# A change to a kernel

A Trainium2 kernel in raw Bass. Each change is traced through the code before it is run; then its result is given, and at the end why.

## The inputs

From the reference program:

~~~python
kernel_name = 'mk_gps_d2_gnn_r16_f355c3'
~~~

The reference program's inputs, by name, type and shape:

~~~text
x: float32 [625, 768]
src: int32 [10000]
dst: int32 [10000]
edge_type_3: int32 [10000]
node_type_3: int32 [625]
L0_gnn_node_emb: float32 [3, 128]
L0_gnn_w_rel1: float32 [3, 896, 896]
L0_gnn_w_root1: float32 [896, 896]
L0_gnn_b1: float32 [896]
L0_gnn_w_rel2: float32 [3, 896, 768]
L0_gnn_w_root2: float32 [896, 768]
L0_gnn_b2: float32 [768]
L0_gnn_w_rel3: float32 [3, 768, 768]
L0_gnn_w_root3: float32 [768, 768]
L0_gnn_b3: float32 [768]
L0_mix_W_qkv: float32 [768, 2304]
L0_mix_b_qkv: float32 [2304]
L0_mix_W_proj: float32 [768, 768]
L0_mix_b_proj: float32 [768]
L0_mix_random_features: float32 [256, 64]
L0_ffn_w_fc: float32 [192, 768]
L0_ffn_b_fc: float32 [192]
L0_ffn_w_proj: float32 [768, 192]
L0_ffn_b_proj: float32 [768]
L0_ffn_alpha_e: float32 [3]
L0_ffn_alpha_r: float32 [3]
L1_gnn_W: float32 [768, 768]
L1_gnn_b: float32 [768]
L1_mix_W_qkv: float32 [768, 2304]
L1_mix_W_proj: float32 [768, 768]
L1_mix_b_proj: float32 [768]
L1_mix_gamma: float32 [768]
L1_mix_beta: float32 [768]
L1_mix_random_features: float32 [256, 64]
L1_ffn_Wg_s: float32 [1, 768, 1536]
L1_ffn_Wu_s: float32 [1, 768, 1536]
L1_ffn_Wd_s: float32 [1, 1536, 768]
L1_ffn_Wg_r: float32 [8, 768, 1536]
L1_ffn_Wu_r: float32 [8, 768, 1536]
L1_ffn_Wd_r: float32 [8, 1536, 768]
L1_ffn_W_router: float32 [768, 8]
L1_ffn_expert_bias: float32 [8]
~~~

## The kernel

This version passes the check below. Parts that the changes do not touch are left out, as marked.

~~~python
from contextlib import ExitStack
import numpy as np
import concourse.bass as bass
from concourse import mybir
F32 = mybir.dt.float32
F32R = mybir.dt.float32r
BF16 = mybir.dt.bfloat16
F16 = mybir.dt.float16
I32 = mybir.dt.int32
U32 = mybir.dt.uint32
ALU = mybir.AluOpType
ACT = mybir.ActivationFunctionType
AX = mybir.AxisListType
P = 128
NODES = 625
TT = (NODES + P - 1) // P
TS = [min(P, NODES - P * t) for t in range(TT)]
ROWS = [(t, 0, P) for t in range(TT - 1)] + [(TT - 1, 0, 112), (TT - 1, 112, TS[TT - 1])]
HN = 314
NT = 2 * HN
D = 768
KD = D // P
# ... lines 23 to 26 left out
EP = 125
ET = EDGES // EP
RELS = 3
# ... lines 30 to 36 left out
EXPERTS = 8
# ... lines 38 to 40 left out
RING_SLOTS = 2
# ... lines 42 to 54 left out
class Stream:
# ... lines 56 to 60 left out
    def split(self, n):
        return self.ring.lo_done, self.base + n + 1
    def views(self, n):
        kt, cols, _ = self.chunks[n]
        slot = (self.base + n) % RING_SLOTS
        return [b[:, slot, 0:kt * cols].rearrange("p (k c) -> p k c", c=cols) for b in (self.ring.hi, self.ring.lo)]
def load_chunk(sp, st, n):
# ... lines 68 to 72 left out
    for c0, c1, src in parts:
        sp.dma_start(dst[:, :, c0:c1], src).then_inc(ring.loaded[g % RING_SLOTS], 16)
# ... lines 75 to 103 left out
V_CHUNK = (0, 1, 3)
# ... lines 105 to 125 left out
def split_product(pe, out, lhs, rhs, first, last):
    for i, (a, b) in enumerate(((0, 0), (0, 1), (1, 0))):
        mm = pe.matmul(out, lhs[a], rhs[b], start=(first and i == 0), stop=(last and i == 2))
    return mm
# ... lines 130 to 167 left out
def phase_attend(k, name, second, rf=None):
    FUNC = ACT.Exp if second else ACT.Relu
    KV_SCALE = 1.0 / MF if second else 1.0 / (DH * MF)
    with ExitStack() as ctx:
        k.begin(ctx)
        st = k.streams[name]
# ... lines 174 to 244 left out
        def _(pe):
            def values(c):
                pe.wait_ge(*st.split(V_CHUNK[c]))
                wh = st.views(V_CHUNK[c])
# ... lines 249 to 257 left out
            def project_unit(p, u):
# ... lines 259 to 262 left out
                if u == 0:
                    pe.wait_ge(*st.split(n))
# ... lines 265 to 296 left out
            def features_q(p):
                for m in range(4):
# ... lines 299 to 312 left out
                    pair = query_pair(m)
# ... lines 314 to 499 left out
        def _(dve):
# ... lines 501 to 534 left out
            def qk_low(p, a, heads=(0, 1)):
                for hd in heads:
                    dve.wait_ge(s["qk_hi"], 2 * qk_count(p, a) - 1 + hd)
                    src, hi = qk_pair[a][own(hd), :, 0:HN], halves(qk[own(hd), a, hd, :].bitcast(F32))
# ... lines 539 to 566 left out
            for p in range(PAIRS):
# ... lines 568 to 588 left out
                for m in range(4):
# ... lines 590 to 593 left out
                    else:
                        ins = dve.scalar_tensor_tensor(halves(phiq[:, m, 1, :]), query_pair(m)[:, :, 0:HN], 0.0, halves(hi),
# ... lines 596 to 626 left out
                for n, hd in enumerate((1, 0) if not second else ()):
                    at_part = halves(at_f[own(hd), p, :])
                    dve.wait_ge(s["at_out"], 2 * p + n + 1)
                    dve.tensor_tensor(at_part, num_pair(hd)[own(hd), :, 0:HN], at_part, ALU.add).then_inc(s["num_f"], 1)
                if second:
# ... lines 632 to 638 stand in the diff
INVERSE_AT = (0, 1, 2, 3, 6, 7)
def phase_project(k, name, src, dst, edge_type, node_emb, node_type):
    flat = k.psum[:].rearrange("p b n -> p (b n)")
    with ExitStack() as ctx:
        k.begin(ctx)
        st = k.streams[name]
        at = k.gnn[:, RELS * TT * NT:(RELS * TT + 2 * KD) * NT].rearrange("p (j a n) -> p j a n", j=KD, a=2)
# ... lines 646 to 651 left out
        over = k.sb("count_over", [P, 2], F32R)
        checks = k.sb("count_checks", [P, TT + 5], F32)
        iota = k.sb("iota", [P, SW], F16)
        src_hot = k.sb("src_hot", [EP, RECOUNT, SW], BF16)
        dst_hot = k.sb("dst_hot", [EP, RECOUNT, NT], BF16)
# ... lines 657 to 659 left out
        cuts = np.cumsum([0, RELS * ET, 2 * RELS * ET, ET, RELS * ET, STEPS, SW, NT, NT]).tolist()
        part = [slice(a, b) for a, b in zip(cuts, cuts[1:])]
        edges_i = spare[0:EP, part[0]].bitcast(I32).rearrange("p (i n) -> p i n", n=ET)
        ends = spare[0:EP, part[1]].rearrange("p (a r n) -> p a r n", a=2, r=RELS)
        kind = spare[0:EP, part[2]]
        weight = spare[0:EP, part[3]].rearrange("p (r n) -> p r n", n=ET)
        keep = spare[:, part[4]]
# ... lines 667 to 669 left out
        s = signals(k, name, (
            "chain", "t_hi", "t_lo", "proj_mm", "proj_out", "raw_loaded0", "raw_loaded1", "ones_f", "ones_r",
            "shift_made", "quot", "upper", "quot2", "low", "top_digit", "decoded", "over_made", "check_mm", "steps_made",
            "edges_loaded", "emb_loaded", "types_loaded", "iota_made", "own_made", "emb_zero", "emb_hi",
            "hot", "tile_mm", "added"))
        raw_loaded = (s["raw_loaded0"], s["raw_loaded1"])
        st.freed.update({c: (s["proj_mm"], TT * (c + 1)) for c in range(3)})
# ... lines 677 to 683 stand in the diff
        def _(sp):
            def raw_tile(t):
                if t >= 2:
                    sp.wait_ge(s["decoded"], t - 1)
                else:
# ... lines 689 to 694 left out
            sp.wait_ge(s["t_lo"], KD)
            sp.dma_start(type_i, node_type.partition_broadcast(P)).then_inc(s["types_loaded"], 16)
            for i, e in enumerate((src, dst, edge_type)):
                sp.dma_start(edges_i[:, i, :], e.rearrange("(p j) -> p j", p=EP)).then_inc(s["edges_loaded"], 16)
# ... lines 699 to 703 left out
        def _(pool):
            k.clear_last(pool)
            pool.iota(own[:], [[0, 1]], base=0, channel_multiplier=1,
                      allow_small_or_imprecise_dtypes=True).then_inc(s["own_made"], 1)
            pool.wait_ge(s["t_lo"], KD)
            pool.iota(iota_i, [[1, SW]], base=0, channel_multiplier=0).then_inc(s["iota_made"], 1)
        @block.tensor
        def _(pe):
            def check():
                pe.wait_ge(s["ones_r"], 1)
                pe.wait_ge(s["decoded"], TT)
                for r in range(RELS):
                    for u in range(TT):
                        for h in range(2):
# ... lines 718 to 752 stand in the diff
                act.activation(at[:, t, 0, :], at_f[:, t, :], ACT.Copy).then_inc(s["t_hi"], 1)
            ring_high(act, st, 1)
            act.wait_ge(s["ones_f"], 1)
            act.activation(k.ones[:], quot[:, 0, 0:P], ACT.Copy).then_inc(s["ones_r"], 1)
            act.wait_ge(s["shift_made"], 1)
# ... lines 758 to 777 left out
        def _(dve):
# ... lines 779 to 785 left out
            def digits(t):
                up = upper[:, t % 2, :]
                dve.wait_ge(s["upper"], t + 1)
                dve.scalar_tensor_tensor(k.C[:, 0, t, :], up, -float(BASE), raw[:, t % 2, :], ALU.mult, ALU.add)\
                    .then_inc(s["low"], 1)
                dve.wait_ge(s["quot2"], t + 1)
                dve.tensor_scalar(k.C[:, 2, t, :], quot2[:, t % 2, :], TO_INT, -TO_INT, ALU.add, ALU.add)\
                    .then_inc(s["top_digit"], 1)
                dve.wait_ge(s["top_digit"], t + 1)
                dve.tensor_reduce(checks[:, t:t + 1], k.C[:, 2, t, :].bitcast(F32), AX.X, ALU.max)
                dve.scalar_tensor_tensor(k.C[:, 1, t, :], k.C[:, 2, t, :].bitcast(F32), -float(BASE), up,
# ... lines 797 to 802 left out
            def largest():
                dve.wait_ge(s["decoded"], TT)
                link(dve.tensor_reduce(checks[:, TT:TT + 1], checks[:, 0:TT], AX.X, ALU.max))
                dve.tensor_scalar(over[:], checks[:, TT:TT + 1].broadcast_to([P, 2]), float(BASE), None, ALU.is_ge)\
                    .then_inc(s["over_made"], 1)
            def type_rows():
# ... lines 809 to 815 left out
                dve.tensor_scalar(k.kind_rows[:, 0:NODES], type_f, own[:, 0:1], None, ALU.is_equal)
            def embedding_low():
                dve.wait_ge(s["emb_hi"], 1)
                dve.tensor_tensor(k.emb[:, 32:32 + RELS], emb_f[:], k.emb[:, 0:RELS].bitcast(F32), ALU.subtract)
            def edges_again():
                dve.wait_ge(s["iota_made"], 1)
                dve.tensor_copy(iota[:], iota_i)
# ... lines 823 to 828 stand in the diff
                link(dve.tensor_copy(kind, edges_i[:, 2, :]))
                for r in range(RELS):
                    ins = dve.tensor_scalar(weight[:, r, :], kind, float(r), None, ALU.is_equal)
                link(ins)
# ... lines 833 to 850 stand in the diff
            dve.memset(shift[:], 0.0).then_inc(s["emb_zero"], 1)
            dve.wait_ge(s["emb_zero"], 1)
            dve.memset(shift[:], -(BASE / 2 - 1) / BASE).then_inc(s["shift_made"], 1)
            for j in range(KD):
                dve.wait_ge(s["t_hi"], j + 1)
                dve.tensor_tensor(at[:, j, 1, :], at_f[:, j, :], at[:, j, 0, :].bitcast(F32), ALU.subtract)\
                    .then_inc(s["t_lo"], 1)
            ring_low(dve, st, 1)
            for i in range(3 * TT):
                c, t = i // TT, i % TT
                x = k.x[0:TS[t], t, c * 256:(c + 1) * 256]
                dve.wait_ge(s["proj_mm"], i + 1)
                dve.tensor_tensor(x, proj_bank(i)[0:TS[t], 0:256], x, ALU.add).then_inc(s["proj_out"], 1)
                if i < 2 * TT:
# ... lines 865 to 897 stand in the diff
TO_INT = 1.5 * 2 ** 23
def count_pieces():
    pieces, seen = [], set()
    for s in range(TT):
        c0 = s * NT
        while c0 < (s + 1) * NT:
            c1 = min((s + 1) * NT, (c0 // 512 + 1) * 512)
            pieces.append((s, c0, c1, c0 // 512 not in seen))
            seen.add(c0 // 512)
            c0 = c1
    return pieces
# ... lines 909 to 916 left out
WINDOW = 96
GROUP = 8
# ... lines 919 to 924 left out
def window_pieces(n):
    first, slope = window_line(n // GROUP)
    w0, pieces = first + slope * (n % GROUP), []
    for t in range(TT):
        c0, end = t * NT + max(0, w0), t * NT + min(NT, w0 + WINDOW)
        while c0 < end:
            c1 = min(end, (c0 // 512 + 1) * 512)
            pieces.append((t, c0, c1, c0 - t * NT - w0))
            c0 = c1
    return pieces
def phase_start(k, src, dst, edge_type, b_qkv, b_proj, rf):
    flat = k.psum[:].rearrange("p b n -> p (b n)")
    with ExitStack() as ctx:
        k.begin(ctx)
        xn = k.sb("n0_xn", [P, TT, D], F32)
        edges_i = k.sb("n0_edges_i", [ET, 3, EP], I32)
        edges_r = k.sb("n0_edges_r", [ET, 3, EP], F32)
        zeros = k.sb("n0_zeros", [1, 512], BF16)
        edges_f = k.sb("n0_edges_f", [EP, 3, ET], F32)
        weight = k.sb("n0_edge_weight", [EP, 1 + RELS, ET], F32)
        iota_i = k.sb("n0_iota_i", [P, SW], I32)
        iota = k.sb("n0_iota", [P, SW], F16)
        begin_i = k.sb("n0_begin_i", [EP, ET], I32)
        begin = k.sb("n0_begin", [EP, ET], F32)
        within = k.sb("n0_within", [EP, ET], F16)
        away = k.sb("n0_away", [EP, 2, SW], F16)
        minus = k.sb("n0_minus", [EP, 2, ET], F32)
        src_hot = k.sb("n0_src_hot", [EP, UNROLL, SW], BF16)
        dst_hot = k.sb("n0_dst_hot", [EP, ET, WINDOW], BF16)
        raw = k.sb("n0_raw", [P, TT * NT], F32)
        s = signals(k, "n0", (
            "x_loaded", "small_in", "edges", "consts", "ones_made", "iota_made", "chain", "var_ready", "root_ready", "xn_ready", "turned",
            "hi_done", "lo_done", "zeros_made", "edges_cast", "edges_turned", "begun", "weighed", "away", "hot", "act_hot", "strip", "tile_mm", "raw_act",
            "raw_dve"))
        block = ctx.enter_context(k.nc.Block())
        edges_t = k.banks[7][0:EP, 0:3 * ET].rearrange("p (i n) -> p i n", n=ET)
# ... lines 961 to 963 left out
        def _(sp):
            for i, e in enumerate((src, dst, edge_type)):
                sp.dma_start(edges_i[:, i, :], e.rearrange("(j p) -> j p", p=EP)).then_inc(s["edges"], 16)
# ... lines 967 to 979 left out
        def _(pool):
            pool.iota(iota_i[:], [[1, SW]], base=0, channel_multiplier=0).then_inc(s["iota_made"], 1)
            for g in range(ET // GROUP):
                first, slope = window_line(g)
                pool.iota(begin_i[:, g * GROUP:(g + 1) * GROUP], [[slope, GROUP]], base=first, channel_multiplier=0)\
# ... lines 985 to 992 left out
        def _(dve):
            link = Link(dve, s["chain"])
            def hot(n):
                if n >= UNROLL:
                    dve.wait_ge(s["tile_mm"], n - UNROLL + 1)
                dve.tensor_scalar(src_hot[:, n % UNROLL, :], iota[0:EP, :], edges_f[:, 0, n:n + 1], weight[:, 0, n:n + 1],
                                  ALU.is_equal, ALU.mult).then_inc(s["hot"], 1)
            def strips(g):
                at = slice(g * GROUP, (g + 1) * GROUP)
                columns = iota[0:EP, 0:WINDOW].rearrange("p (o w) -> p o w", o=1).broadcast_to([EP, GROUP, WINDOW])
                places = within[:, at].rearrange("p (j o) -> p j o", o=1).broadcast_to([EP, GROUP, WINDOW])
                dve.tensor_tensor(dst_hot[:, at, :], columns, places, ALU.is_equal).then_inc(s["strip"], 1)
            def low(i):
                t, j0, j1 = X_TURNS[i]
                dve.wait_ge(s["hi_done"], i + 1)
                at = slice(t * P, t * P + TS[t])
# ... lines 1009 to 1028 left out
            link(dve.scalar_tensor_tensor(weight[:, 0, :], weight[:, 3, :], float(BASE ** 2), weight[:, 0, :],
                                          ALU.mult, ALU.add))
            dve.tensor_scalar(minus[:, 1, :], weight[:, 0, :], -1.0, None, ALU.mult).then_inc(s["weighed"], 1)
            for n in range(FIRST_HOTS):
                if n % GROUP == 0:
                    strips(n // GROUP)
                if n not in ON_ACT:
                    hot(n)
# ... lines 1037 to 1044 left out
            for n in range(FIRST_HOTS, ET):
                if n % GROUP == 0:
                    strips(n // GROUP)
                if n not in ON_ACT:
                    hot(n)
# ... lines 1050 to 1052 left out
            dve.wait_ge(s["tile_mm"], ET)
            dve.tensor_copy(raw[:, RAW_CUT:TT * NT], flat[:, RAW_CUT:TT * NT]).then_inc(s["raw_dve"], 1)
        @block.scalar
        def _(act):
            def hot(n):
                i = ON_ACT.index(n)
                if n >= UNROLL:
                    act.wait_ge(s["tile_mm"], n - UNROLL + 1)
                act.activation(away[:, i % 2, :], iota[0:EP, :], ACT.Abs, bias=minus[:, 0, n:n + 1]).then_inc(s["away"], 1)
                act.wait_ge(s["away"], i + 1)
                act.activation(src_hot[:, n % UNROLL, :], away[:, i % 2, :], ACT.Relu, bias=weight[:, 0, n:n + 1],
# ... lines 1064 to 1070 left out
            for n in ON_ACT:
                if n < FIRST_HOTS:
                    hot(n)
# ... lines 1074 to 1076 left out
            for n in range(FIRST_HOTS - ACT_LEAD, ET):
                if n + ACT_LEAD in ON_ACT and n + ACT_LEAD >= FIRST_HOTS:
                    hot(n + ACT_LEAD)
# ... lines 1080 to 1082 left out
            act.wait_ge(s["tile_mm"], ET)
            act.wait_ge(s["small_in"], 64)
            for c in range(0, RAW_CUT, 1024):
                act.activation(raw[:, c:c + 1024], flat[:, c:c + 1024], ACT.Copy).then_inc(s["raw_act"], 1)
        @block.tensor
        def _(pe):
            def turn(i):
# ... lines 1090 to 1093 left out
                else:
                    pe.wait_ge(s["hot"], 1)
# ... lines 1096 to 1100 left out
            for b in range(7):
                pe.matmul(k.banks[b], zeros[:, 0:P], zeros[:], start=True, stop=False, skip_group_check=True)
# ... lines 1103 to 1107 left out
            for n in range(ET):
# ... lines 1109 to 1112 left out
                else:
                    pe.wait_ge(s["hot"], n + 1 - len([m for m in ON_ACT if m < n]))
                u = n % UNROLL
                for t, c0, c1, h0 in window_pieces(n):
                    mm = pe.matmul(flat[:, c0:c1], src_hot[:, u, t * P:(t + 1) * P], dst_hot[:, n, h0:h0 + c1 - c0],
                                   start=False, stop=n == ET - 1, skip_group_check=True)
                mm.then_inc(s["tile_mm"], 1)
                i, rest = divmod(n - TURN_AT, TURN_EVERY)
                if 0 <= i < len(X_TURNS) and rest == 0:
# ... lines 1122 to 1128 stand in the diff
    chunks = 0
    for c, (_, w) in enumerate(cuts):
        groups = [(0, 1), (2, 3)] if w == P else [(0,), (1,), (2,), (3,)]
        for group in groups:
            for i, r in enumerate(group):
# ... lines 1134 to 1144 left out
def phase_rgcn(k, name, h_in, h_out, d_in, d_out, bias, layer):
# ... lines 1146 to 1148 left out
    with ExitStack() as ctx:
        k.begin(ctx)
        st = k.streams[name]
# ... lines 1152 to 1156 left out
        s = signals(k, name, (
            "small", "chain", "y_mm", "y_hi", "y_lo", "g_mm", "g_read", "h_f", "h_hi", "h_lo",
            "sum_mm", "sum_read", "ew_zero", "ew_mm", "ew_hi", "ew_lo"))
        if layer == 0:
            pos = k.sb(f"{name}_pos", [P, HN], F32)
            cnt = k.sb(f"{name}_cnt", [P, HN], F32)
# ... lines 1163 to 1181 left out
        ends = {chunk_of[c, r][0]: (kind, c, r) for kind, c, r in jobs if kind != "G"}
        splits = {job: n + RING_SLOTS for n, job in ends.items() if n + RING_SLOTS <= len(st.chunks)}
# ... lines 1184 to 1191 left out
        def _(pool):
            k.clear_last(pool)
            if layer == 0:
                edges = k.total_dram.rearrange("p (t n) -> p t n", n=NT)
                for r in range(RELS):
                    counts = k.C[:, r, :, :].bitcast(F32)
# ... lines 1198 to 1205 left out
        def _(pe):
            def sum_counts(r):
                if r == 2:
                    pe.wait_ge(s["sum_read"], 2)
                for t in range(TT):
                    for h in range(2):
                        mm = pe.matmul(k.pair[2 + r % 2][:, h, 0:HN], k.ones[:], k.C[:, r, t, h * HN:(h + 1) * HN],
                                       start=(t == 0), stop=(t == TT - 1))
                mm.then_inc(s["sum_mm"], 1)
            def embed_products(n):
                w = st.chunks[n][1]
                pe.wait_ge(*st.split(n))
                if n >= 1:
                    pe.wait_ge(s["ew_lo"], n)
                for a, v in enumerate(st.views(n)):
                    mm = pe.matmul(k.banks[3][0:EMB_ROWS, 0:w], k.emb[:], v[:, KD, :], start=(a == 0), stop=(a == 1))
# ... lines 1222 to 1228 stand in the diff
                n, off = chunk_of[c, r]
                if kind == "Y":
                    w = width(c, r)
                    pe.wait_ge(*st.split(n))
                    wh = [v[:, :, off:off + w] for v in st.views(n)]
                    for t in range(TT):
# ... lines 1235 to 1237 left out
                        for j in range(full):
                            mm = split_product(pe, k.banks[i % 3][0:TS[t], 0:w],
                                               [h_in(j)[:, a, t * P:t * P + TS[t]] for a in range(2)],
                                               [v[:, j, :] for v in wh], j == 0, j == kt - 1)
# ... lines 1242 to 1248 left out
                        if layer == 0 and i == 4:
                            sum_counts(2)
                    continue
                for m in range(cuts[c][1] // P):
                    i = g_at[c, r] + m
                    pair = k.pair[2 + i % 2]
# ... lines 1255 to 1258 left out
                    if kind == "G":
                        v, col = y_of[c, r]
                        pe.wait_ge(s["y_lo"], TT * (v + 1))
                        for t in range(TT):
                            for a in range(2):
                                for h in range(2):
                                    mm = pe.matmul(pair[:, h, 0:HN], y[0:TS[t], v % 2, t, a, col + m * P:col + (m + 1) * P],
                                                   k.C[0:TS[t], r, t, h * HN:(h + 1) * HN],
                                                   start=(t == 0 and a == 0), stop=(t == TT - 1 and a == 1))
                    else:
                        pe.wait_ge(*st.split(n))
                        cols = slice(off + m * P, off + (m + 1) * P)
                        wh = [v[:, :, cols] for v in st.views(n)]
                        for j in range(full):
                            mm = split_product_wide(pe, pair, [v[:, j, :] for v in wh],
                                                    lambda b_, h: h_in(j)[:, b_, h * HN:(h + 1) * HN], j == 0, j == kt - 1)
                        if layer == 0:
                            pe.wait_ge(s["ew_lo"], n + 1)
                            for h in range(2):
                                mm = pe.matmul(pair[:, h, 0:HN], ew[0:TYPE_ROWS, n % 2, cols],
                                               k.kind_rows[0:TYPE_ROWS, h * HN:(h + 1) * HN], start=False, stop=True)
# ... lines 1280 to 1313 left out
                        i = 2 * c + m
                        act.wait_ge(s["h_f"], i + 1)
                        act.activation(h_out(i)[:, 0, :], acc[:, m, :], ACT.Copy).then_inc(s["h_hi"], 1)
        @block.vector
# ... lines 1318 to 1324 stand in the diff
                ins.then_inc(s["sum_read"], 1)
                dve.wait_ge(s["sum_read"], 2 * r + h + 1)
                link(dve.reciprocal(cnt[:], cnt[:]))
                link(dve.tensor_tensor(k.inv[:, r, h * HN:(h + 1) * HN], cnt[:], pos[:], ALU.mult))
# ... lines 1329 to 1338 left out
            for job in jobs:
                kind, c, r = job
                if kind == "Y":
# ... lines 1342 to 1353 left out
                    continue
                ms = cuts[c][1] // P
                for m in range(ms):
                    i = g_at[c, r] + m
                    src = k.pair[2 + i % 2][:, :, 0:HN]
# ... lines 1359 to 1387 left out
        mm = pe.transpose(banks[j // 4][:, (j % 4) * P:(j % 4) * P + TS[t]], src[0:TS[t], j * P:(j + 1) * P],
                          k.ident[0:TS[t], 0:TS[t]])
    return mm
def turned_high(act, k, t, banks):
    for bank, (j0, j1) in zip(banks, ((0, 4), (4, KD))):
        src = bank[:, 0:(j1 - j0) * P].rearrange("p (j n) -> p j n", n=P)[:, :, 0:TS[t]]
        ins = act.activation(k.xt[:, j0:j1, 0, t * P:t * P + TS[t]], src, ACT.Copy)
    return ins
def turned_low(dve, k, t, banks):
    for bank, (j0, j1) in zip(banks, ((0, 4), (4, KD))):
        src = bank[:, 0:(j1 - j0) * P].rearrange("p (j n) -> p j n", n=P)[:, :, 0:TS[t]]
        at = slice(t * P, t * P + TS[t])
        ins = dve.tensor_tensor(k.xt[:, j0:j1, 1, at], src, k.xt[:, j0:j1, 0, at].bitcast(F32), ALU.subtract)
# ... lines 1401 to 1414 left out
GELU_C = float(np.sqrt(2.0 / np.pi))
# ... lines 1416 to 1420 left out
UNITS_H = ((0, CUT, 0), (0, CUT, 1), (CUT, NT, 0), (CUT, NT, 1))
LAST_ROWS = [("R", 0), ("R", 1), ("R", 2), ("G", 0), ("G", 1), ("G", 2), ("R", 3), ("R", 4), ("G", 3), ("G", 4)]
def phase_last_layer_ffn(k, name, h_in, bias, w_fc, b_fc, w_proj, b_proj, alpha_e, alpha_r):
# ... lines 1424 to 1427 left out
    with ExitStack() as ctx:
        k.begin(ctx)
        st = k.streams[name]
# ... lines 1431 to 1444 left out
        half = k.sb(f"{name}_half", [P, 3], F32)
# ... lines 1446 to 1518 left out
        def _(pe):
# ... lines 1520 to 1545 left out
            def root_tile(c, t):
# ... lines 1547 to 1549 left out
                wh = st.views(4 * c + 3)
# ... lines 1551 to 1554 left out
            def turn_node(t):
# ... lines 1556 to 1560 left out
                if t >= 2:
                    pe.wait_ge(s["t_lo"], t - 1)
                turn_into(pe, k, xn(t), t, turn_banks(t)).then_inc(s["turned"], 1)
            def hidden(u):
                c0, c1, g = UNITS_H[u]
                pe.wait_ge(s["t_lo"], 3 if c0 == 0 else TT)
# ... lines 1567 to 1592 left out
            for t in range(TT):
                for r in range(RELS):
                    at = RELS * t + r
                    mm = pe.transpose(k.banks[7][0:TS[t], at:at + 1], k.inv[0:1, r, t * P:t * P + TS[t]], k.ident[0:1, 0:1])
            mm.then_inc(s["inv_turned"], 1)
            for n, (kind, c, r) in enumerate(body):
                if kind == "Y":
                    pe.wait_ge(*st.split(4 * c + r))
                    wh = st.views(4 * c + r)
# ... lines 1602 to 1614 left out
                else:
                    pe.wait_ge(*st.split(4 * c + 3))
# ... lines 1617 to 1620 left out
            pe.wait_ge(*st.split(4 * LAST + 3))
# ... lines 1622 to 1643 left out
        def _(act):
# ... lines 1645 to 1667 left out
            def hidden_in(u):
                c0, c1, g = UNITS_H[u]
# ... lines 1670 to 1673 left out
            def tanh(u):
                c0, c1, g = UNITS_H[u]
                act.wait_ge(s["g_in"], u + 1)
                act.activation(th[u], sq[u], ACT.Tanh, scale=GELU_C).then_inc(s["g_tanh"], 1)
            def hidden_high(u):
                c0, c1, g = UNITS_H[u]
                act.wait_ge(s["h_g"], u + 1)
                act.activation(h[0:HP, g, 0, c0:c1], hf[u], ACT.Copy).then_inc(s["h_hi"], 1)
# ... lines 1682 to 1745 left out
        def _(dve):
# ... lines 1747 to 1813 left out
            def low(t):
                dve.wait_ge(s["t_hi"], t + 1)
                turned_low(dve, k, t, turn_banks(t)).then_inc(s["t_lo"], 1)
# ... lines 1817 to 1819 left out
            def cubic(u):
                c0, c1, g = UNITS_H[u]
# ... lines 1822 to 1824 left out
            def gated(u):
                c0, c1, g = UNITS_H[u]
# ... lines 1827 to 1829 left out
            def hidden_low(u):
                c0, c1, g = UNITS_H[u]
# ... lines 1832 to 1924 left out
            scale2(1)
            for t in range(1, TT):
                low2(t)
def gnn_block(k, I):
# ... lines 1929 to 1936 stand in the diff
        k.inv = k.a[:].rearrange("p t d -> p (t d)")[:, 0:RELS * NT].rearrange("p (r n) -> p r n", r=RELS)
        k.total_dram = k.nc.dram_tensor("count_total_dram", (P, TT * NT), F32).ap()
        k.kind_rows = k.sb("types_sb", [P, NT], F32R)
        k.emb = k.sb("emb_sb", [P, EMB_ROWS], F32R)
        phase_project(k, "p0", I["src"], I["dst"], I["edge_type_3"], I["L0_gnn_node_emb"], I["node_type_3"])
        hb = k.gnn[:, RELS * TT * NT:].rearrange("p (j a n) -> p j a n", j=K1, a=2)
# ... lines 1943 to 1949 left out
def phase_mix_out(k, name, b_proj, gamma, beta, x_src, bias, router, shared):
    UNITS = 3 * TT
    BANKS = 6
    with ExitStack() as ctx:
        k.begin(ctx)
        st = k.streams[name]
        at = k.sb(f"{name}_at", [P, KD, 2, NT], F32R)
# ... lines 1957 to 1968 left out
        s = signals(k, name, (
            "rows_loaded", "x_loaded", "total_loaded", "chain", "shift_made", "t_hi", "t_lo", "xn_made", "u_mm", "proj_out",
# ... lines 1971 to 1982 left out
        def _(sp):
# ... lines 1984 to 1990 left out
            sp.wait_ge(s["t_lo"], KD)
# ... lines 1992 to 2006 left out
        def _(pe):
            def unit(u, src):
                n, t = divmod(u, TT)
                if t == 0:
                    pe.wait_ge(*st.split(n))
                wh = st.views(n)
                if BANKS <= u < UNITS + BANKS:
                    pe.wait_ge(s["y_lo"], u - BANKS + 1)
                elif u >= UNITS + BANKS:
                    pe.wait_ge(s["proj_out"], u - BANKS - UNITS + 1)
                for j in range(KD):
                    if u == UNITS:
                        pe.wait_ge(s["t_lo"], j + 1)
                    mm = split_product(pe, unit_bank(u)[0:TS[t], 0:256],
                                       [src[:, j, a, t * P:t * P + TS[t]] for a in range(2)],
                                       [w[:, j, :] for w in wh], j == 0, j == KD - 1)
                mm.then_inc(s["u_mm"], 1)
            def message(i):
                t, c = divmod(i, 2)
                if i < BANKS:
                    pe.wait_ge(s["proj_out"], UNITS - BANKS + i + 1)
# ... lines 2028 to 2048 left out
        def _(act):
# ... lines 2050 to 2073 left out
            def attended_high(j):
                if j == KD - 1:
                    act.wait_ge(s["last_head"], 1)
                act.activation(at[:, j, 0, :], at_f[:, j, :], ACT.Copy).then_inc(s["t_hi"], 1)
# ... lines 2078 to 2106 left out
        def _(dve):
# ... lines 2108 to 2113 left out
            def attended_low(j):
                dve.wait_ge(s["t_hi"], j + 1)
                dve.tensor_tensor(at[:, j, 1, :], at_f[:, j, :], at[:, j, 0, :].bitcast(F32), ALU.subtract)\
                    .then_inc(s["t_lo"], 1)
# ... lines 2118 to 2137 left out
            def attended(i):
# ... lines 2139 to 2142 left out
                dve.tensor_tensor(part, unit_bank(UNITS + i)[0:ts, 0:256], part, ALU.add).then_inc(s["proj_out"], 1)
                dve.wait_ge(s["proj_out"], i + 1)
# ... lines 2145 to 2241 left out
def phase_router_shared(k, name, wg, wu, wd, routed):
# ... lines 2243 to 2245 left out
    with ExitStack() as ctx:
# ... lines 2247 to 2253 left out
        iota = k.sb(f"{name}_iota", [P, P], F32)
# ... lines 2255 to 2260 left out
        hot = k.sb(f"{name}_hot", [P, TT, 2, EXPERTS], F32)
# ... lines 2262 to 2267 left out
        ones = k.sb(f"{name}_ones", [P, P], BF16)
# ... lines 2269 to 2274 left out
        before = k.sb(f"{name}_before", [P, 2, EXPERTS + 1], F32)
        doubles = k.sb(f"{name}_doubles", [P, 1], F32)
        ends = k.sb(f"{name}_ends", [P, 1], F32)
# ... lines 2278 to 2282 left out
        at = k.sb(f"{name}_at", [P, TT, 2], F32)
# ... lines 2284 to 2337 left out
        def _(pool):
# ... lines 2339 to 2341 left out
            pool.iota(spare_i[:], [[1, 1]], base=SPARE, channel_multiplier=1).then_inc(s["iota_made"], 1)
# ... lines 2343 to 2349 left out
            pool.indirect_dma_start(first_small[0:SMALL, :], None, k.xn_dram,
                                    bass.IndirectOffsetOnAxis(k.small_from[0:SMALL, 0:1], 0)).then_inc(s["small_in"], 16)
        @block.tensor
        def _(pe):
            def views(i):
                return [w[:, i % SPL, :].rearrange("p (k c) -> p k c", c=GC) for w in (whi, wlo)]
# ... lines 2356 to 2385 left out
            def gate_up(f):
# ... lines 2387 to 2389 left out
                for g, pair in ((0, gate_pair(f)), (1, up_pair(f))):
# ... lines 2391 to 2396 left out
                    wh = views(2 * c + g)
# ... lines 2398 to 2401 left out
            def down(c):
                pe.wait_ge(s["lo_done"], 5 + c)
                wh = views(4 + c)
# ... lines 2405 to 2455 left out
        def _(act):
# ... lines 2457 to 2459 left out
            act.activation(halves(turned[:]), logit_pair[:, :, 0:HN], ACT.Identity, bias=k.router_b[:, 0:1]).then_inc(s["logits_out"], 1)
# ... lines 2461 to 2465 left out
            for f in range(FT):
# ... lines 2467 to 2469 left out
                act.activation(halves(act_g[:, f % 2, :]), gate_pair(f)[:, :, 0:HN], ACT.Silu).then_inc(s["silu"], 1)
# ... lines 2471 to 2488 left out
        def _(dve):
            link = Link(dve, s["chain"])
            def choose():
# ... lines 2492 to 2509 left out
                dve.tensor_tensor(selb[:], hot[:, :, 0, :], hot[:, :, 1, :], ALU.add).then_inc(s["sel_made"], 1)
# ... lines 2511 to 2667 left out
RING = 6
# ... lines 2669 to 2688 left out
def phase_routed_experts(k, name, routed, shared):
    with ExitStack() as ctx:
# ... lines 2691 to 2823 left out
        def _(act):
            def weight_high(j, i):
                slot = i % RING
                act.wait_ge(loaded[i % RAWS], j * (16 * NC // RAWS) + (SHARED_LOADS[i % RAWS] + 16 * (i // RAWS + 1)))
                act.wait_ge(s["used"], j * NC + (i + 1))
                act.activation(whi[:, slot, :], raw[i % RAWS], ACT.Copy).then_inc(s["hi_done"], 1)
# ... lines 2830 to 2914 left out
        def _(dve):
# ... lines 2916 to 2932 left out
            def next_rows(j):
                dve.tensor_copy(from_now[:], k.job_from[:, bass.ds(j, 1)]).then_inc(s["from_made"], 1)
            def rows_out(j):
                dve.wait_ge(s["scattered"], 16 * j + 16)
                dve.tensor_copy(to_now[:], k.job_to[:, bass.ds(j, 1)])
                dve.tensor_copy(w_now[:], k.job_w[:, bass.ds(j, 1)]).then_inc(s["now_made"], 1)
# ... lines 2939 to 2977 left out
            def double_job(j):
                for i in range(NC):
# ... lines 2980 to 2993 left out
                    if i == 1:
                        dve.tensor_copy(k.small_from[:], k.job_from[:, bass.ds(j + (MAIN + 1), 1)]).then_inc(s["small_from_made"], 1)
                        next_rows(j + 1)
                    if i == 9:
                        dve.wait_ge(s["small_scattered"], 16 * j + 16)
                        dve.tensor_copy(small_to[:], k.job_to[:, bass.ds(j + MAIN, 1)])
                        dve.tensor_copy(small_w[:], k.job_w[:, bass.ds(j + MAIN, 1)]).then_inc(s["small_now_made"], 1)
# ... lines 3001 to 3177 left out
def phase_shared_last(k, name, wg, wu, wd, out):
    SPL = 3
    CH = 6
    with ExitStack() as ctx:
# ... lines 3182 to 3184 left out
        after, between = RING * CH_ELEMS + SPL * WE_MOE, SPL * WE_MOE
# ... lines 3186 to 3227 left out
        def _(pe):
            def views(i):
                return [w[:, i % SPL, :].rearrange("p (k c) -> p k c", c=GC) for w in (whi, wlo)]
            def gate_up(f):
# ... lines 3232 to 3234 left out
                for g, pair in ((0, gate_pair(f)), (1, up_pair(f))):
# ... lines 3236 to 3239 left out
                    wh = views(2 * c + g)
# ... lines 3241 to 3244 left out
            def down():
                for c in range(2):
                    wait_low(pe, 4 + c)
                    wh = views(4 + c)
# ... lines 3249 to 3277 left out
        def _(act):
# ... lines 3279 to 3285 left out
            for f in range(FT):
# ... lines 3287 to 3289 left out
                act.activation(halves(act_g[:, f % 2, :]), gate_pair(f)[:, :, 0:HN], ACT.Silu).then_inc(s["silu"], 1)
# ... lines 3291 to 3376 left out
def build(nc, I, out):
    with ExitStack() as ctx:
        k = Kit(nc, ctx)
        k.x_in = I["x"]
        psum = ctx.enter_context(nc.psum_tensor("psum", [P, 8, 512], F32))
        k.psum = psum
        k.banks = [psum[:, b, :] for b in range(8)]
        k.pair = [psum[:, 2 * b:2 * b + 2, :] for b in range(4)]
# ... lines 3385 to 3415 left out
        for st, after in zip(in_order, in_order[1:]):
# ... lines 3417 to 3452 left out
~~~

## The check

Each version is built for the chip and then run in the instruction-level simulator with its race detector on. The run must end, and the outputs must be finite and agree with the reference within bounds. A version can fail by a data race, a semaphore race, a deadlock, NaN or inf, wrong values, a read of memory that it has not written, or a refusal by the build. The simulator fills memory that was never written with NaN and refuses most reads of bytes that still belong to an earlier tile.

## Change 1, to the kernel above

~~~diff
--- before.py
+++ after.py
@@ -632,7 +632,10 @@
                     for n, hd in enumerate((1, 0)):
                         dve.wait_ge(s["at_mm"], 2 * p + n + 1)
                         dve.tensor_copy(halves(at_f[own(hd), p, :]), num_pair(hd)[own(hd), :, 0:HN]).then_inc(s["num_f"], 1)
-CHECK_AT = 12
+CHECK_AT = 10
+LOOP_AT = 11
+LAST_COLS = 2 * TT
+LAST_BANKS = (6, 7, 0, 1, 2)
 EMBED_AT = 7
 EMBED_TILE = 3
 PROJ_BANKS = 4
@@ -677,7 +680,9 @@
         block = ctx.enter_context(k.nc.Block())
         pieces = count_pieces()
         def proj_bank(i):
-            return k.banks[2 + i % PROJ_BANKS]
+            if i < LAST_COLS:
+                return k.banks[2 + i % PROJ_BANKS]
+            return k.banks[LAST_BANKS[i - LAST_COLS]]
         def steps_needed(eng):
             return eng.value_load(k.steps[0:1, 0:1], min_val=1, max_val=STEPS)
         @block.sync
@@ -718,35 +723,58 @@
                             pe.matmul(k.pair[0][:, h, 0:HN], k.ones[:], k.C[:, r, u, h * HN:(h + 1) * HN],
                                       start=(r == 0 and u == 0), stop=(r == RELS - 1 and u == TT - 1))
                 pe.wait_ge(s["over_made"], 1)
-                pe.matmul(k.banks[7][:, 0:2], k.ones[:], over[:], start=True, stop=True).then_inc(s["check_mm"], 1)
+                pe.matmul(k.banks[1][:, HN:HN + 2], k.ones[:], over[:], start=True, stop=True).then_inc(s["check_mm"], 1)
+            def count_again():
+                pe.wait_ge(s["proj_out"], LAST_COLS + 1)
+                pe.wait_ge(s["steps_made"], 1)
+                steps = steps_needed(pe)
+                with pe.Fori(0, steps) as g:
+                    pe.wait_ge(s["added"], g * TT + TT + 1)
+                    for u in range(RECOUNT):
+                        pe.wait_ge(s["hot"], g * RECOUNT + (u + 1))
+                        for t, c0, c1, opens in pieces:
+                            mm = pe.matmul(flat[:, c0:c1], src_hot[:, u, t * P:(t + 1) * P],
+                                           dst_hot[:, u, c0 - t * NT:c1 - t * NT], start=(u == 0 and opens),
+                                           stop=u == RECOUNT - 1, skip_group_check=True)
+                        mm.then_inc(s["tile_mm"], 1)
+                return steps
+            def first_tiles():
+                pe.wait_ge(*st.split(0))
+                wh = st.views(0)
+                for j in range(KD):
+                    pe.wait_ge(s["t_lo"], j + 1)
+                    for t in range(PROJ_BANKS):
+                        mm = split_product(pe, proj_bank(t)[0:TS[t], 0:256],
+                                           [at[:, j, a, t * P:t * P + TS[t]] for a in range(2)],
+                                           [w[:, j, :] for w in wh], j == 0, j == KD - 1)
+                        if j == KD - 1:
+                            mm.then_inc(s["proj_mm"], 1)
+            first_tiles()
             for c in range(3):
                 pe.wait_ge(*st.split(c))
                 wh = st.views(c)
                 for t in range(TT):
                     i = c * TT + t
-                    if i >= PROJ_BANKS:
+                    if i < PROJ_BANKS:
+                        continue
+                    if i < LAST_COLS:
                         pe.wait_ge(s["proj_out"], i - PROJ_BANKS + 1)
+                    if i > LOOP_AT:
+                        pe.wait_ge(s["added"], steps * TT + (i - LOOP_AT + 1))
                     for j in range(KD):
-                        if i == 0:
-                            pe.wait_ge(s["t_lo"], j + 1)
                         mm = split_product(pe, proj_bank(i)[0:TS[t], 0:256],
                                            [at[:, j, a, t * P:t * P + TS[t]] for a in range(2)],
                                            [w[:, j, :] for w in wh], j == 0, j == KD - 1)
                     mm.then_inc(s["proj_mm"], 1)
                     if i == CHECK_AT:
                         check()
-            pe.wait_ge(s["proj_out"], 3 * TT)
-            pe.wait_ge(s["steps_made"], 1)
-            steps = steps_needed(pe)
-            with pe.Fori(0, steps) as g:
-                pe.wait_ge(s["added"], g * TT + 1)
-                for u in range(RECOUNT):
-                    pe.wait_ge(s["hot"], g * RECOUNT + (u + 1))
-                    for t, c0, c1, opens in pieces:
-                        mm = pe.matmul(flat[:, c0:c1], src_hot[:, u, t * P:(t + 1) * P],
-                                       dst_hot[:, u, c0 - t * NT:c1 - t * NT], start=(u == 0 and opens),
-                                       stop=u == RECOUNT - 1, skip_group_check=True)
-                    mm.then_inc(s["tile_mm"], 1)
+                    if i == LOOP_AT:
+                        steps = count_again()
+            pe.wait_ge(s["proj_out"], LOOP_AT + 1)
+            for t in range(TT):
+                for h in range(2):
+                    mm = pe.matmul(k.pair[2][:, h, 0:HN], k.ones[:], k.C[:, 0, t, h * HN:(h + 1) * HN],
+                                   start=(t == 0), stop=(t == TT - 1))
         @block.scalar
         def _(act):
             for t in range(KD):
@@ -823,6 +851,7 @@
                 link(dve.memset(keep, 1.0))
                 for r in range(RELS):
                     dve.memset(keep[:, r * (STEPS // RELS):r * (STEPS // RELS) + 1], 0.0)
+                    dve.memset(k.slots[:, r * (STEPS // RELS):(r + 1) * (STEPS // RELS)], r)
                 dve.wait_ge(s["edges_loaded"], 48)
                 for r in range(RELS):
                     dve.tensor_copy(ends[:, :, r, :], edges_i[:, 0:2, :])
@@ -833,18 +862,36 @@
             def steps_to_take():
                 dve.wait_ge(s["check_mm"], 1)
                 a, b, c, d = [checks[:, TT + 1 + i:TT + 2 + i] for i in range(4)]
-                dve.tensor_copy(a, k.banks[7][:, 0:1])
+                dve.tensor_copy(a, k.banks[1][:, HN:HN + 1])
                 link(dve.tensor_reduce(b, k.pair[0][:, :, 0:HN], AX.XY, ALU.add))
                 link(dve.tensor_scalar(b, b, float(EDGES), None, ALU.not_equal))
                 link(dve.tensor_tensor(c, a, b, ALU.add))
                 link(dve.tensor_scalar(d, c, 0.5, None, ALU.is_gt))
                 dve.tensor_scalar(k.steps[:], d, float(STEPS - 1), 1.0, ALU.mult, ALU.add)
-                dve.tensor_scalar(k.slots[:, 0:1], d, -float(RELS), float(RELS), ALU.mult, ALU.add)
-                dve.memset(k.slots[:, 1:STEPS // RELS], 0)
-                for r in range(1, RELS):
-                    ins = dve.memset(k.slots[:, r * (STEPS // RELS):(r + 1) * (STEPS // RELS)], r)
-                ins.then_inc(s["steps_made"], 1)
+                dve.tensor_scalar(weight, weight, d[0:EP, :], None, ALU.mult)
+                dve.tensor_scalar(keep[:, 0:1], d, -1.0, 1.0, ALU.mult, ALU.add).then_inc(s["steps_made"], 1)
                 dve.wait_ge(s["steps_made"], 1)
+            def count_again():
+                dve.memset(checks[:, 0:1], 0.0).then_inc(s["tile_mm"], RECOUNT)
+                dve.memset(checks[:, 1:2], 0.0).then_inc(s["added"], TT + 1)
+                steps_to_take()
+                ends_by_slot = ends.rearrange("e a r (g u) -> e a u (r g)", u=RECOUNT)
+                weight_by_slot = weight.rearrange("e r (g u) -> e u (r g)", u=RECOUNT)
+                steps = steps_needed(dve)
+                with dve.Fori(0, steps) as g:
+                    slot = dve.value_load(k.slots[0:1, bass.ds(g, 1)], min_val=0, max_val=RELS - 1)
+                    for u in range(RECOUNT):
+                        dve.wait_ge(s["tile_mm"], g * RECOUNT + (u + 1))
+                        dve.tensor_scalar(src_hot[:, u, :], iota[0:EP, :], ends_by_slot[:, 0, u, bass.ds(g, 1)], None,
+                                          ALU.is_equal)
+                        dve.tensor_scalar(dst_hot[:, u, :], iota[0:EP, 0:NT], ends_by_slot[:, 1, u, bass.ds(g, 1)],
+                                          weight_by_slot[:, u, bass.ds(g, 1)], ALU.is_equal, ALU.mult).then_inc(s["hot"], 1)
+                    dve.wait_ge(s["tile_mm"], g * RECOUNT + 2 * RECOUNT)
+                    dve.wait_ge(s["added"], g * TT + TT + 1)
+                    for t in range(TT):
+                        c = k.C[:, bass.ds(slot, 1), t, :].rearrange("p a n -> p (a n)")
+                        dve.scalar_tensor_tensor(c, c.bitcast(F32), keep[:, bass.ds(g, 1)], flat[:, t * NT:(t + 1) * NT],
+                                                 ALU.mult, ALU.add).then_inc(s["added"], 1)
             dve.memset(quot[:, 0, 0:P], 1.0).then_inc(s["ones_f"], 1)
             dve.memset(k.kind_rows[:, NODES:NT].bitcast(F32), 0.0)
             link(dve.memset(k.emb[:].bitcast(F32), 0.0))
@@ -865,33 +912,15 @@
                     decode(i)
                 if i == 2 * TT - 1:
                     largest()
+                    edges_again()
                 if i in (TT, 2 * TT):
                     ring_low(dve, st, 1 + i // TT)
                 if i == EMBED_AT:
                     type_rows()
                 if i == EMBED_AT + 1:
                     embedding_low()
-                if i == 2 * TT + 1:
-                    edges_again()
-            dve.memset(checks[:, 0:1], 0.0).then_inc(s["tile_mm"], RECOUNT)
-            dve.memset(checks[:, 1:2], 0.0).then_inc(s["added"], 1)
-            steps_to_take()
-            ends_by_slot = ends.rearrange("e a r (g u) -> e a u (r g)", u=RECOUNT)
-            weight_by_slot = weight.rearrange("e r (g u) -> e u (r g)", u=RECOUNT)
-            steps = steps_needed(dve)
-            with dve.Fori(0, steps) as g:
-                slot = dve.value_load(k.slots[0:1, bass.ds(g, 1)], min_val=0, max_val=RELS)
-                for u in range(RECOUNT):
-                    dve.wait_ge(s["tile_mm"], g * RECOUNT + (u + 1))
-                    dve.tensor_scalar(src_hot[:, u, :], iota[0:EP, :], ends_by_slot[:, 0, u, bass.ds(g, 1)], None, ALU.is_equal)
-                    dve.tensor_scalar(dst_hot[:, u, :], iota[0:EP, 0:NT], ends_by_slot[:, 1, u, bass.ds(g, 1)],
-                                      weight_by_slot[:, u, bass.ds(g, 1)], ALU.is_equal, ALU.mult).then_inc(s["hot"], 1)
-                dve.wait_ge(s["tile_mm"], g * RECOUNT + 2 * RECOUNT)
-                dve.wait_ge(s["added"], g * TT + 1)
-                for t in range(TT):
-                    c = k.C_or_spare[:, bass.ds(slot, 1), t, :].rearrange("p a n -> p (a n)")
-                    dve.scalar_tensor_tensor(c, c.bitcast(F32), keep[:, bass.ds(g, 1)], flat[:, t * NT:(t + 1) * NT],
-                                             ALU.mult, ALU.add).then_inc(s["added"], 1)
+                if i == CHECK_AT:
+                    count_again()
 UNROLL = 16
 SW = TT * P
 BASE = 256
@@ -1122,7 +1151,7 @@
                     turn(i)
 EMB_ROWS = 32 + RELS
 TYPE_ROWS = 96 + RELS
-RECOUNT = 2
+RECOUNT = 1
 STEPS = RELS * ET // RECOUNT
 def rgcn_plan(d_out):
     cuts, jobs, chunk_of, y_of, y_jobs = column_cuts(d_out), [], {}, {}, []
@@ -1222,7 +1251,6 @@
                 mm.then_inc(s["ew_mm"], 1)
             if layer == 0:
                 embed_products(0)
-                sum_counts(0)
                 sum_counts(1)
             for job in jobs:
                 kind, c, r = job
@@ -1318,7 +1346,8 @@
         def _(dve):
             link = Link(dve, s["chain"])
             def inverse(r, h):
-                dve.wait_ge(s["sum_mm"], r + 1)
+                if r >= 1:
+                    dve.wait_ge(s["sum_mm"], r)
                 sums = k.pair[2 + r % 2][:, h, 0:HN]
                 dve.tensor_scalar(pos[:], sums, 0.0, None, ALU.is_gt)
                 ins = dve.tensor_scalar(cnt[:], sums, 1.0, None, ALU.max)
@@ -1929,8 +1958,7 @@
     with ExitStack() as ctx:
         k.enter(ctx)
         k.gnn = k.sb("gnn_sb", [P, (RELS * TT + 2 * K1) * NT], F32R)
-        k.C_or_spare = k.gnn[:, 0:(RELS + 1) * TT * NT].rearrange("p (r t n) -> p r t n", t=TT, n=NT)
-        k.C = k.C_or_spare[:, 0:RELS]
+        k.C = k.gnn[:, 0:RELS * TT * NT].rearrange("p (r t n) -> p r t n", t=TT, n=NT)
         k.ones = k.sb("ones_r", [P, P], F32R)
         k.steps = k.sb("count_steps", [P, 1], I32)
         k.slots = k.sb("count_slots", [P, STEPS], I32)
~~~

### Trace

1. The diff by hunk.
   - Constants: CHECK_AT 12 to 10; new LOOP_AT 11, LAST_COLS 10, LAST_BANKS (6, 7, 0, 1, 2).
   - `proj_bank`: tiles 10..14 move to banks 6, 7, 0, 1, 2.
   - PE: the over-check goes to bank 1 columns 314:316; `first_tiles` interleaves tiles 0..3; the recount loop runs after tile 11; the final matmuls sum relation 0 into `k.pair[2]`.
   - DVE: `k.slots` is filled in `edges_again`; `steps_to_take` scales `weight` and sets `keep[:, 0:1]`; the loop moves to i == 10; `edges_again` moves to i == 9.
   - RECOUNT 2 to 1, so STEPS = 3*ET.
   - rgcn: `sum_counts(0)` is gone, and `inverse` waits on `sum_mm` for r, only when r >= 1.
   - `C_or_spare` is gone.

2. `first_tiles`. Tiles 0..3 open groups in banks 2, 3, 4, 5, one group per bank, `j == 0` starting and `j == KD - 1` stopping. Each bank is its own zero region, so interleaving clears nobody's bits. `proj_mm` rises to 1..4 in tile order at j = 5. The loop then skips i < 4. Tile 4 raises it to 5, which is what `st.freed` expects for chunk 0 (TT * 1).

3. Projection banks. Tile 4 uses bank 2 after `proj_out` >= 1. Tile 9 uses bank 3 after `proj_out` >= 6, when tile 5 has been read. Tile 10 uses bank 6 and tile 11 bank 7 with no wait. Are these free? Tiles 0..9 use only 2..5, the check uses 0 and 1, and the loop has not begun. They are free within this phase.

4. Check. PE writes pair[0] (banks 0, 1; columns 0:314), then `k.banks[1][:, HN:HN + 2]` with start=True. That clears bank 1's bits, not its data, by the Trainium skill's PSUM page, and the group in columns 0:314 is already complete. DVE waits for `check_mm`, reads column 314, and reduces `[:, :, 0:HN]`, which excludes it. `over_made` comes from `largest()` at i = 9, before DVE needs tile 10. No cycle.

5. Does the loop handshake close? DVE adds 1 to `tile_mm` and 6 to `added`. At g = 0, DVE passes `tile_mm` >= 1 and raises `hot` to 1. PE needs `added` >= 6 and `hot` >= 1, then makes `tile_mm` 2. DVE needs g*1 + 2 = 2, then raises `added` to 11. At g = 1, PE needs 11 and DVE needs `tile_mm` >= 2 to rewrite the hot tiles. In the last trip g = steps-1, PE needs 5*steps + 1, supplied by the trip before. Every count is exact.

6. Entry to the loop. The matmuls cover columns 0..3139, banks 0..6. PE waits `proj_out` >= 11, so tiles 0..10 are read, bank 6 included. `steps_made` >= 1 follows DVE's reads of banks 0 and 1. Tile 11 sits unread in bank 7, outside the loop's banks. DVE enters its loop after tile 10 without needing tile 11. No deadlock.

7. Exit of the loop. Before the last trip's adds, `added` is 5s + 1.
   - Tile 12 waits for 5s + 2: t = 0 read columns 0..627, the only reader of bank 0. DVE next reads 628..1255, banks 1 and 2.
   - Tile 13 waits for 5s + 3: bank 1's readers t = 0 and t = 1 are done; DVE is on 1256..1883, banks 2 and 3.
   - Tile 14 waits for 5s + 4: bank 2's readers t = 1 and t = 2 are done; DVE is on 1884..2511, banks 3 and 4.
   
   No bank is shared at any point.

8. `at` survives? The old no-recount trip wrote slot 3, columns overlapping `at`, which is still needed for tiles 12..14. Now slots hold 0, 1 or 2 only, so writes remain in C. With d = 0, `weight` becomes 0, `keep[:, 0]` becomes 1, steps = 1, and C*1 + 0 leaves relation 0 alone. With d = 1, `weight` is unchanged, `keep[:, 0]` is 0 and steps is 3*ET. Column r*ET begins relation r with keep 0, and `(r g)` with u = 1 matches. Values hold in both cases.

9. DVE hazards. `d` is linked before `weight` and `keep` use it. `weight` and the earlier `keep` memsets precede linked instructions. The new writes precede the wait on `steps_made`, carried by the last of them in a strict FIFO queue. `k.slots` is filled before later linked ops and its `value_load`. `d[0:EP, :]` is a [125, 1] fp32 scalar matching the operand's partitions. Legal.

10. `edges_again` at i = 9 needs `iota_made` and `edges_loaded` 48; both issuers show a wait on `t_lo` >= KD, long met. Type rows were taken at i = 7, in separate parts. At i = 10 `ring_low` is issued before `count_again`.

11. Space: `keep` grows by 1.5*ET columns inside `spare`, whose definition is left out, so whether it fits cannot be shown here. The hot tiles shrink by 1280 and 1256 bytes, against 6*ET bytes more for `k.slots`.

12. The final sum writes banks 4 and 5 and reads `k.C[:, 0, t]` for t up to 4. Tile 14's wait covers only adds t = 0..2; are t = 3 and 4 covered? PE also waits `proj_out` >= 12. DVE issues tile 11's add after all loop adds, and the VectorE queue is FIFO, with the add's semaphore fired on completion. That closes both the C reads and DVE's reads of banks 4 and 5. DVE may then read 7, 0, 1, 2, all different.

13. That sum has no `then_inc`, and `inverse(0, h)` reads pair[2] without a wait. What orders it? The two are in different Blocks. The printed rgcn code already takes `k.emb` and `k.C`, written by DVE in the last phase, on PE without a wait, and Pool begins by clearing the last phase's semaphores. Both need a completed phase boundary; what the Block does at its end is not shown. Within rgcn, `embed_products(0)` uses bank 3 and `sum_counts(1)` pair[3], so banks 4 and 5 survive. `sum_counts(2)` waits `sum_read` >= 2, the two halves of relation 0.

14. `sum_mm`: relation 1 makes it 1 and relation 2 makes it 2; `inverse` waits for r = 1 and 2. Consistent.

15. Weighing. No printed line yields a fault. The riskiest access is the read of pair[2] across the phase boundary, resting on the Block's completion; within the phase it is `k.C[:, 0, 3:5]`, closed by `pe.wait_ge(s["proj_out"], LOOP_AT + 1)`. The space in `spare` is the other residue. The forecast is a pass.

Verdict before the run: it passes the check (chance of passing: 83 in 100).

### Result

The version passed the check. It also gave the right result on a Trainium2 chip.

## Why change 1 passed

A near version failed with a data race:

~~~text
PsumBankConflict: PSUM bank conflict (core 0): PE WRITE(psum) and the earlier DVE READ(psum) both use PSUM bank 7, partitions 0-31, and nothing orders them: the earlier instruction is DVE instruction #359 and engine PE is only synchronized with DVE instructions through #346.
Prior Instruction I-3700 : DVE TensorTensor wait:S[p0_proj_mm]>=11 out=[dt.float32@x_sb_set+512:[[3840, 128], [1, 256]]] in=[dt.float32@psum_set+3584:[[4096, 128], [1, 256]], dt.float32@x_sb_set+512:[[3840, 128], [1, 256]]] op=AluOpType.add  update:S[p0_proj_out]++1
[cut]
~~~

From that version to this one (the hunks that bear on the fault; 8 others are left out):

~~~diff
--- before.py
+++ after.py
@@ -636,4 +636,5 @@
 LOOP_AT = 11
 LAST_COLS = 2 * TT
+LAST_BANKS = (6, 7, 0, 1, 2)
 EMBED_AT = 7
 EMBED_TILE = 3
@@ -682,6 +683,5 @@
             if i < LAST_COLS:
                 return k.banks[2 + i % PROJ_BANKS]
-            half = (i - LAST_COLS) % 2
-            return k.banks[7][:, half * 256:(half + 1) * 256]
+            return k.banks[LAST_BANKS[i - LAST_COLS]]
         def steps_needed(eng):
             return eng.value_load(k.steps[0:1, 0:1], min_val=1, max_val=STEPS)
@@ -724,11 +724,11 @@
                                       start=(r == 0 and u == 0), stop=(r == RELS - 1 and u == TT - 1))
                 pe.wait_ge(s["over_made"], 1)
-                pe.matmul(k.banks[6][:, 0:2], k.ones[:], over[:], start=True, stop=True).then_inc(s["check_mm"], 1)
+                pe.matmul(k.banks[1][:, HN:HN + 2], k.ones[:], over[:], start=True, stop=True).then_inc(s["check_mm"], 1)
             def count_again():
-                pe.wait_ge(s["proj_out"], LAST_COLS)
+                pe.wait_ge(s["proj_out"], LAST_COLS + 1)
                 pe.wait_ge(s["steps_made"], 1)
                 steps = steps_needed(pe)
                 with pe.Fori(0, steps) as g:
-                    pe.wait_ge(s["added"], g * TT + 1)
+                    pe.wait_ge(s["added"], g * TT + TT + 1)
                     for u in range(RECOUNT):
                         pe.wait_ge(s["hot"], g * RECOUNT + (u + 1))
@@ -755,8 +756,10 @@
                 for t in range(TT):
                     i = c * TT + t
-                    if i >= PROJ_BANKS:
-                        pe.wait_ge(s["proj_out"], i - (PROJ_BANKS if i < LAST_COLS + 2 else 2) + 1)
                     if i < PROJ_BANKS:
                         continue
+                    if i < LAST_COLS:
+                        pe.wait_ge(s["proj_out"], i - PROJ_BANKS + 1)
+                    if i > LOOP_AT:
+                        pe.wait_ge(s["added"], steps * TT + (i - LOOP_AT + 1))
                     for j in range(KD):
                         mm = split_product(pe, proj_bank(i)[0:TS[t], 0:256],
~~~

The tightest place is tile 11. PE issues it right after `check()`, with no `proj_out` wait, while DVE may still be adding tile 10. `return k.banks[LAST_BANKS[i - LAST_COLS]]` keeps this safe: tile 10 sits in bank 6 and tile 11 in bank 7.

The near version put both in bank 7, as halves of 256 columns. Its wait for tile 11 was `proj_out` >= 11 - 4 + 1 = 8, which covers tiles 0..7 only. The message names the DVE add that waits for `p0_proj_mm` >= 11, which is tile 10's. It reads `psum_set+3584`, and 3584 = 7 * 512, so bank 7 from column 0. The message does not name the PE write; it is likely tile 11's first matmul, into columns 256..511.

The rule comes from the message and the Trainium skill's PSUM page: disjoint columns do not help, because a conflict is judged by bank and 32-partition quadrant.

Banks 0, 1 and 2 are then reused for tiles 12..14 behind `pe.wait_ge(s["added"], steps * TT + (i - LOOP_AT + 1))`, that is 5s + 2, 5s + 3 and 5s + 4. Bank 6 is reused by the loop behind `proj_out` >= 11. What removing those waits would do was not run.

The trace in hindsight. The forecast was right. Step 3 decided it, by giving tiles 10 and 11 the fresh banks 6 and 7; steps 6 and 7 closed the reuse of bank 6 and of banks 0, 1 and 2, and their counts hold when recounted.

Step 12 is false where it says "DVE may then read 7, 0, 1, 2". PE has waited for `proj_out` >= 12, so tile 11's read of bank 7 is complete and only 0, 1 and 2 remain. The conclusion stands.

Step 13 is also inexact where it says that PE takes `k.emb` and `k.C` "without a wait". The printed `embed_products` begins with `pe.wait_ge(*st.split(n))`, a wait on `ring.lo_done`, and `sum_counts` follows it. No wait names the DVE writes of `k.emb` or `k.C`, but those reads alone do not prove that a completed phase boundary is needed.

Step 11 rested on the left-out definition of `spare`, and step 13 on what the Block does at its end, which is not shown. The pass settles for this build that the space fits and that the checker accepts the read of `k.pair[2]` in the next phase.

To carry over. When matmul outputs are moved to new PSUM banks, check each write against the last other-engine read of the whole bank, not of its columns, and count which tile the wait before that write really covers.
